# A change to a kernel

A Trainium2 kernel in Tile for eight cores. Each change is traced through the code before it is run; then its result is given, and at the end why.

## The inputs

From the reference program:

~~~python
kernel_name = 'mk_adj_preln_d1_adj_768_a9e594'
def setup_float32(seed: int = 0):
    np.random.seed(seed)
    _w = jnp.asarray
    def _rec_inputs():
        import jax
        import jax.numpy as jnp
        _gk = jax.random.key(0)
        x = -0.0004039 + 1 * jax.random.normal(jax.random.fold_in(_gk, 1), (128, 64, 768), jnp.float32)
        _a = jax.random.bernoulli(jax.random.fold_in(_gk, 2), 0.0625, (128, 64, 64))
        _a = jnp.logical_or(_a, jnp.swapaxes(_a, -1, -2))
        _a = jnp.logical_or(_a, jnp.eye(64, dtype=bool))
        _af = _a.astype(jnp.float32)
        adj = _af
        return x, adj
    x, adj = _rec_inputs()
    def _L0_gnn_setup():
        import jax, jax.numpy as jnp
        import numpy as np
        B, S, H, L = (32, 512, 768, 2)
        def _layer_norm(z, a, b, eps=0.001):
            mu = jnp.mean(z, axis=-1, keepdims=True)
            sigma = jnp.std(z, axis=-1, keepdims=True, ddof=1)
            return (z - mu) / (sigma + eps) * a + b
        key = jax.random.key(0)
        ks = jax.random.split(key, 6)
        hidden_state = jax.random.normal(ks[0], (B, S, H), dtype=jnp.float32)
        adjacency_matrix = (jax.random.uniform(ks[1], (B, S, S)) < 0.2).astype(jnp.float32)
        W_left = 0.05 * jax.random.normal(ks[2], (L, H, H), dtype=jnp.float32)
        W_right = 0.05 * jax.random.normal(ks[3], (L, H, H), dtype=jnp.float32)
        W_lin = 0.05 * jax.random.normal(ks[4], (L, H, H), dtype=jnp.float32)
        b_lin = jnp.zeros((L, H), dtype=jnp.float32)
        ln_a = jnp.ones((L, H), dtype=jnp.float32)
        ln_b = jnp.zeros((L, H), dtype=jnp.float32)
        return {'hidden_state': hidden_state, 'adjacency_matrix': adjacency_matrix, 'W_left': W_left, 'W_right': W_right, 'W_lin': W_lin, 'b_lin': b_lin, 'ln_a': ln_a, 'ln_b': ln_b}
    _L0_gnn_all = _L0_gnn_setup()
    _L0_gnn_in = {k: v for k, v in _L0_gnn_all.items() if k in ('W_left', 'W_right', 'W_lin', 'b_lin', 'ln_a', 'ln_b', )}
    del _L0_gnn_all
    return {
        "x": x,
        "adj": adj,
        "L0_gnn_W_left": _L0_gnn_in["W_left"],
        "L0_gnn_W_right": _L0_gnn_in["W_right"],
        "L0_gnn_W_lin": _L0_gnn_in["W_lin"],
        "L0_gnn_b_lin": _L0_gnn_in["b_lin"],
        "L0_gnn_ln_a": _L0_gnn_in["ln_a"],
        "L0_gnn_ln_b": _L0_gnn_in["ln_b"],
    }
def setup_inputs():
    return {k: jnp.asarray(v).astype(jnp.bfloat16) for k, v in setup_float32(0).items()}
~~~

## The kernel

This version passes the check below.

~~~python
import math
from concourse import bass, mybir
from concourse.libnrt import (
    PhysicalAddress,
    get_dma_mask_from_physical,
    logical_to_physical_core_id,
)
from concourse.masks import make_identity
BF = mybir.dt.bfloat16
F32 = mybir.dt.float32
ACT = mybir.ActivationFunctionType
ALU = mybir.AluOpType
P = 128
D = 768
KC = 6
S = 64
NT = 8
VIA_DRAM = {0, 1, 2, 3}
def input_shard_spec():
    s = ("core_a", "core_b", "hbm")
    return {"x": (s, None, None), "adj": (s, None, None)}
def kernel(tc, ins, outs):
    nc = tc.nc
    x = ins["x"][:, :, :].rearrange("b s d -> (b s) d").rearrange("(t p) d -> p t d", p=P)
    adj = ins["adj"]
    wl_d, wr_d, wn_d = (ins["L0_gnn_" + k] for k in ("W_left", "W_right", "W_lin"))
    b_d, a_d, lb_d = (ins["L0_gnn_" + k] for k in ("b_lin", "ln_a", "ln_b"))
    out_v = (
        outs[0][:, :, :]
        .rearrange("b s d -> (b s) d")
        .rearrange("(r t p) d -> p r t d", r=8, p=P)
    )
    temper = 1.0 / math.sqrt(D)
    with (
        tc.sbuf_pool(name="const", bufs=1) as cp,
        tc.sbuf_pool(name="work", bufs=2) as wp,
        tc.psum_pool(name="pbig", bufs=2) as pbig,
        tc.psum_pool(name="pq", bufs=3) as pq,
        tc.psum_pool(name="pu", bufs=1) as pu,
        tc.tile_pool(name="dram", bufs=1, space=bass.MemoryType.DRAM) as dp,
    ):
        warm = cp.tile([P, 2], F32, name="warm")
        nc.vector.memset(warm[:], 0.0)
        nc.scalar.activation(warm[:], warm[:], ACT.Exp)
        ident = cp.tile([P, P], BF, name="ident")
        make_identity(nc, ident[:])
        half = cp.tile([P, 2], F32, name="half")
        nhalf = cp.tile([P, 2], F32, name="nhalf")
        nc.gpsimd.memset(half[:], 0.5)
        nc.gpsimd.memset(nhalf[:], -0.5)
        xt = cp.tile([P, NT, D], BF, name="xt")
        wq = [cp.tile([P, 2, KC, D], BF, name=f"wq{l}") for l in range(2)]
        wt = [cp.tile([P, KC, D], BF, name=f"wt{l}") for l in range(2)]
        def load_w(dst, src):
            nc.sync.dma_start(out=dst, in_=src.rearrange("(c p) h -> p c h", p=P))
        adj_t = cp.tile([P, 4, P], BF, name="adj_t")
        adj_n = cp.tile([P, NT, S], BF, name="adj_n")
        lnrow = cp.tile([2 * KC, P], BF, name="lnrow")
        bias_bc = cp.tile([P, 2, D], BF, name="bias_bc")
        a1_bc = cp.tile([P, D], BF, name="a1_bc")
        b1_bc = cp.tile([P, D], BF, name="b1_bc")
        def bcast(ap):
            return ap.unsqueeze(0).to_broadcast([P, D])
        nc.sync.dma_start(out=xt[:, 0:2, :], in_=x[:, 0:2, :])
        load_w(wq[0][:, 0], wl_d[0])
        load_w(wq[0][:, 1], wr_d[0])
        adj_r = adj[:, :, :].rearrange("(a m) i j -> a i m j", a=2)
        adj_nr = adj[:, :, :].rearrange("(t a) j i -> a j t i", a=2)
        for a in range(2):
            nc.sync.dma_start(
                out=adj_t[a * S : (a + 1) * S].rearrange("i g (b j) -> i (g b) j", b=2),
                in_=adj_r[a],
            )
        for a in range(2):
            nc.sync.dma_start(out=adj_n[a * S : (a + 1) * S], in_=adj_nr[a])
        wn0 = wp.tile([P, KC, D], BF, name="wn", bufs=1)
        load_w(wn0[:], wn_d[0])
        nc.sync.dma_start(out=xt[:, 2:, :], in_=x[:, 2:, :])
        nc.gpsimd.dma_start(out=bias_bc[:, 0, :], in_=bcast(b_d[0]))
        nc.gpsimd.dma_start(out=lnrow[0:KC], in_=a_d[0].rearrange("(c p) -> c p", p=P))
        nc.gpsimd.dma_start(out=lnrow[KC:], in_=lb_d[0].rearrange("(c p) -> c p", p=P))
        nc.gpsimd.dma_start(out=bias_bc[:, 1, :], in_=bcast(b_d[1]))
        nc.gpsimd.dma_start(out=a1_bc[:], in_=bcast(a_d[1]))
        nc.gpsimd.dma_start(out=b1_bc[:], in_=bcast(lb_d[1]))
        NE = 4
        ets = [cp.tile([P, P], BF, name=f"et{i}") for i in range(NE)]
        hlins = [cp.tile([P, D + 1], BF, name=f"hl{i}") for i in range(4)]
        for t in ets:
            nc.gpsimd.memset(t[:], 0.0)
        for t in hlins:
            nc.gpsimd.memset(t[:, D : D + 1], 1.0)
        flip = [0]
        def evac(out, in_):
            flip[0] ^= 1
            if flip[0]:
                nc.scalar.copy(out, in_)
            else:
                nc.vector.tensor_copy(out, in_)
        def trbank(n):
            pt = pq.tile([P, 512], F32, name="q")
            return pt[:].bitcast(BF)[:, :n]
        def transpose_w(dst, src):
            for hc in range(KC):
                pt = trbank(D)
                for oc in range(KC):
                    nc.tensor.transpose(
                        pt[:, oc * P : (oc + 1) * P], src[:, oc, hc * P : (hc + 1) * P], ident[:]
                    )
                evac(dst[:, hc, :], pt)
        def first_norm(t, hT):
            mv = wp.tile([P, 2], F32, name="mv")
            st = wp.tile([P, 2, 6], F32, name="st")
            for i in range(2):
                nc.vector.bn_stats(st[:, i, :], xt[:, t, i * 384 : (i + 1) * 384])
            nc.vector.bn_aggr(mv[:], st[:])
            rs = wp.tile([P, 1], F32, name="rs")
            nm = wp.tile([P, 1], F32, name="nm")
            nc.vector.tensor_scalar_add(rs[:], mv[:, 1:2], 1e-5)
            nc.gpsimd.tensor_tensor(rs[:], rs[:], nhalf[:, :1], op=ALU.pow)
            nc.vector.scalar_tensor_tensor(
                nm[:], mv[:, 0:1], -1.0, rs[:], op0=ALU.mult, op1=ALU.mult
            )
            h = wp.tile([P, D], BF, name="n", bufs=4)
            nc.scalar.activation(h[:], xt[:, t, :], ACT.Relu, bias=nm[:], scale=rs[:])
            pt = trbank(D)
            for c in range(KC):
                nc.tensor.transpose(pt[:, c * P : (c + 1) * P], h[:, c * P : (c + 1) * P], ident[:])
            evac(hT, pt.rearrange("p (c t) -> p c t", c=KC))
        adjT = cp.tile([P, NT, S], BF, name="adjT")
        mask = cp.tile([P, NT, 2, S], BF, name="mask")
        lnT = cp.tile([P, 2 * KC], F32, name="lnT")
        def masks():
            pt = trbank(4 * P)
            for g in range(4):
                nc.tensor.transpose(pt[:, g * P : (g + 1) * P], adj_t[:, g, :], ident[:])
            nc.vector.tensor_copy(
                adjT[:].rearrange("p (a g) i -> p g a i", a=2),
                pt.rearrange("p (g a i) -> p g a i", g=4, a=2),
            )
            for b in range(2):
                r = slice(b * S, (b + 1) * S)
                nc.gpsimd.affine_select(
                    out=mask[r, :, 0, :], in_=adjT[r], pattern=[[0, NT], [-1, S]],
                    compare_op=ALU.is_ge, fill=0.0, base=0, channel_multiplier=1,
                )
                nc.gpsimd.affine_select(
                    out=mask[r, :, 1, :], in_=adj_n[r], pattern=[[0, NT], [1, S]],
                    compare_op=ALU.is_gt, fill=0.0, base=0, channel_multiplier=-1,
                )
        def lnparams():
            pt = trbank(2 * KC)
            nc.tensor.transpose(pt, lnrow[:], ident[: 2 * KC, : 2 * KC])
            nc.vector.tensor_copy(lnT[:], pt)
        cnt = {"hl": 0, "et": 0}
        def q_of(l, hT):
            q = wp.tile([P, 2 * KC, P], BF, name="q", bufs=4)
            for b in range(3):
                ps = pq.tile([P, 512], F32, name="q")
                for i in range(4):
                    s, m = divmod(b * 4 + i, KC)
                    for k in range(KC):
                        nc.tensor.matmul(
                            ps[:, i * P : (i + 1) * P],
                            wq[l][:, s, k, m * P : (m + 1) * P],
                            hT[:, k, :],
                            start=k == 0,
                            stop=k == KC - 1,
                        )
                evac(q[:, b * 4 : b * 4 + 4, :], ps[:].rearrange("p (c t) -> p c t", c=4))
            return q
        def hlin_of(l, hT):
            ps = pbig.tile([P, 2, 512], F32, name="big")
            for j in range(2):
                for k in range(KC):
                    nc.tensor.matmul(
                        ps[:, j, :384],
                        hT[:, k, :],
                        wt[l][:, k, j * 384 : (j + 1) * 384],
                        start=k == 0,
                        stop=k == KC - 1,
                    )
            ht = hlins[cnt["hl"] % 4]
            cnt["hl"] += 1
            nc.vector.tensor_tensor(
                ht[:, :D].rearrange("p (j o) -> p j o", j=2),
                ps[:, :, :384],
                bias_bc[:, l, :].rearrange("p (j o) -> p j o", j=2),
                op=ALU.add,
            )
            return ht
        def u_of(ts, hTs, qs):
            n = len(ts)
            up = pu.tile([P, 2, 2, S], F32, name="u")
            for i in range(n):
                qv = qs[i][:].rearrange("p (s c) t -> p s c t", s=2)
                for k in range(KC - 1, -1, -1):
                    for a in range(2):
                        c = slice(a * S, (a + 1) * S)
                        nc.tensor.matmul(
                            up[c, i, :, :],
                            hTs[i][:, k, c],
                            qv[:, :, k, c],
                            start=k == KC - 1,
                            stop=k == 0,
                        )
            return up
        def softmax_of(ts, up):
            n = len(ts)
            um = wp.tile([P, 2, 2, S], F32, name="um")
            nc.vector.tensor_tensor(
                um[:, :n], up[:, :n], mask[:, ts[0] : ts[0] + n], op=ALU.mult
            )
            us = wp.tile([P, 2, S], F32, name="us")
            nc.vector.tensor_tensor(us[:, :n], um[:, :n, 0, :], um[:, :n, 1, :], op=ALU.add)
            e = wp.tile([P, 2, S], BF, name="e")
            nc.scalar.activation(e[:, :n], us[:, :n], ACT.Exp, scale=temper)
            res = []
            for i in range(n):
                et = ets[cnt["et"] % NE]
                cnt["et"] += 1
                for a in range(2):
                    r = slice(a * S, (a + 1) * S)
                    nc.vector.tensor_tensor(
                        et[r, a * S : (a + 1) * S], e[r, i], adjT[r, ts[i]], op=ALU.mult
                    )
                res.append(et)
            return res
        def ctx_norm(et, hl):
            mv = wp.tile([P, 2], F32, name="mv")
            sm = wp.tile([P, 1], F32, name="sm")
            ps = pbig.tile([P, 2, 512], F32, name="big")
            st = wp.tile([P, 2, 6], F32, name="st")
            for j in (1, 0):
                nc.tensor.matmul(
                    ps[:, j, : 384 + j],
                    et[:],
                    hl[:, j * 384 : (j + 1) * 384 + j],
                    start=True,
                    stop=True,
                )
            for j in (1, 0):
                nc.vector.bn_stats(st[:, j, :], ps[:, j, :384])
            nc.vector.bn_aggr(mv[:], st[:])
            sg = wp.tile([P, 1], F32, name="sg")
            nc.gpsimd.tensor_tensor(sg[:], mv[:, 1:2], half[:, :1], op=ALU.pow)
            nc.vector.tensor_scalar(
                sm[:], ps[:, 1, 384:385], 1e-10, 1e-3, op0=ALU.add, op1=ALU.mult
            )
            nc.vector.scalar_tensor_tensor(
                sm[:], sg[:], math.sqrt(D / (D - 1)), sm[:], op0=ALU.mult, op1=ALU.add
            )
            rs = wp.tile([P, 1], F32, name="rs")
            nm = wp.tile([P, 1], F32, name="nm")
            nc.vector.reciprocal(rs[:], sm[:])
            nc.vector.scalar_tensor_tensor(
                nm[:], mv[:, 0:1], -1.0, rs[:], op0=ALU.mult, op1=ALU.mult
            )
            nt = wp.tile([P, D], BF, name="n", bufs=4)
            nc.scalar.activation(
                nt[:].rearrange("p (j o) -> p j o", j=2),
                ps[:, :, :384],
                ACT.Identity,
                bias=nm[:],
                scale=rs[:],
            )
            return nt
        def flip_norm(nts, hT2):
            for c0 in range(0, KC, 4):
                nch = min(4, KC - c0)
                pt = trbank(nch * 2 * P)
                for c in range(nch):
                    for i in range(2):
                        nc.tensor.transpose(
                            pt[:, (c * 2 + i) * P : (c * 2 + i + 1) * P],
                            nts[i][:, (c0 + c) * P : (c0 + c + 1) * P],
                            ident[:],
                        )
                for c in range(nch):
                    k = c0 + c
                    nc.scalar.activation(
                        hT2[:, k, :], pt[:, c * 2 * P : (c + 1) * 2 * P], ACT.Relu,
                        bias=lnT[:, KC + k : KC + k + 1], scale=lnT[:, k : k + 1],
                    )
        def final(t, nt):
            o = cp.tile([P, D], BF, name=f"o{t}")
            nc.vector.tensor_tensor(nt[:], nt[:], a1_bc[:], op=ALU.mult)
            nc.vector.tensor_tensor(nt[:], nt[:], b1_bc[:], op=ALU.add)
            nc.vector.scalar_tensor_tensor(
                o[:], nt[:], 0.0, xt[:, t, :], op0=ALU.max, op1=ALU.add
            )
            return o
        hT1 = [wp.tile([P, KC, 2 * P], BF, name="hT", bufs=5) for _ in range(4)]
        def view(hTs, t):
            return hTs[t // 2][:, :, (t % 2) * P : (t % 2 + 1) * P]
        for t in range(2):
            first_norm(t, view(hT1, t))
        hT2 = []
        def layer0(g):
            ts = [2 * g, 2 * g + 1]
            hs = [view(hT1, t) for t in ts]
            qs = [q_of(0, h) for h in hs]
            if g == 0:
                transpose_w(wt[0], wn0)
                masks()
                lnparams()
            up = u_of(ts, hs, qs)
            ets_ = softmax_of(ts, up)
            hls = [hlin_of(0, h) for h in hs]
            if g < 3:
                for t in ts:
                    first_norm(t + 2, view(hT1, t + 2))
            nts = [ctx_norm(ets_[i], hls[i]) for i in range(2)]
            h2 = wp.tile([P, KC, 2 * P], BF, name="hT", bufs=5)
            flip_norm(nts, h2)
            hT2.append(h2)
        for g in range(4):
            layer0(g)
            if g == 0:
                wn1 = wp.tile([P, KC, D], BF, name="wn", bufs=1)
                load_w(wq[1][:, 0], wl_d[1])
                load_w(wq[1][:, 1], wr_d[1])
                load_w(wn1[:], wn_d[1])
            if g == 1:
                transpose_w(wt[1], wn1)
        recv = []
        for t in range(NT):
            if t in VIA_DRAM:
                recv.append(dp.tile([7, P, D], BF, name=f"recv{t}"))
            else:
                recv.append(cp.tile([P, 7, D], BF, name=f"recv{t}"))
        def slot(t, r):
            return recv[t][r] if t in VIA_DRAM else recv[t][:, r, :]
        with tc.collective(
            replica_groups=[list(range(8))],
            shared_outs=[r[:] for r in recv],
            sems=NT,
        ) as cc:
            def send(t, o):
                for arm in tc.SwitchCoreId([mybir.EngineType.Pool, mybir.EngineType.SP], n=256):
                    rank = arm.logical % 8
                    root = logical_to_physical_core_id(arm.logical - rank, arm.node_id_4)
                    if rank == 0:
                        total = 0
                        for r in range(1, 8):
                            src = logical_to_physical_core_id(arm.logical + r, arm.node_id_4)
                            total += bin(get_dma_mask_from_physical(src % 128, root)).count("1")
                        nc.sync.dma_start(out=out_v[:, 0, t, :], in_=o[:])
                        cc.wait_entry_barrier(synchronizes=[recv[t][:]])
                        cc.wait_inc(cc.sems[t], total, acquire=[recv[t][:]])
                        src = recv[t][:].rearrange("r p f -> p r f") if t in VIA_DRAM else recv[t][:]
                        nc.sync.dma_start(out=out_v[:, 1:, t, :], in_=src)
                    else:
                        pa = PhysicalAddress.from_phys(root)
                        cc.remote_dma(
                            slot(t, rank - 1),
                            o[:],
                            remote_sem=cc.sems[t],
                            pid=pa.pnc,
                            routing_id=pa.rid,
                            dma_engine_mask=get_dma_mask_from_physical(int(arm) % 128, root),
                        )
            for ts in [[0, 1], [2, 3], [4, 5], [6], [7]]:
                hs = [view(hT2, t) for t in ts]
                qs = [q_of(1, h) for h in hs]
                up = u_of(ts, hs, qs)
                ets_ = softmax_of(ts, up)
                hls = [hlin_of(1, h) for h in hs]
                nts = [ctx_norm(ets_[i], hls[i]) for i in range(len(ts))]
                for i, t in enumerate(ts):
                    send(t, final(t, nts[i]))
~~~

## The check

Each version is built for the chip and then run in the instruction-level simulator with its race detector on. The run must end, and the outputs must be finite and agree with the reference within bounds. A version can fail by a data race, a semaphore race, a deadlock, NaN or inf, wrong values, a read of memory that it has not written, or a refusal by the build. The simulator fills memory that was never written with NaN and refuses most reads of bytes that still belong to an earlier tile. Tile gives a tile its slot at its first write; tiles of one tag take their slots in the order in which the code first writes them, while other ready work may be reordered; a deadlock over slots is found when the kernel is built.

## Change 1, to the kernel above

~~~diff
--- before.py
+++ after.py
@@ -63,6 +63,7 @@
             return ap.unsqueeze(0).to_broadcast([P, D])
         nc.sync.dma_start(out=xt[:, 0:2, :], in_=x[:, 0:2, :])
         load_w(wq[0][:, 0], wl_d[0])
+        nc.sync.dma_start(out=xt[:, 2:4, :], in_=x[:, 2:4, :])
         load_w(wq[0][:, 1], wr_d[0])
         adj_r = adj[:, :, :].rearrange("(a m) i j -> a i m j", a=2)
         adj_nr = adj[:, :, :].rearrange("(t a) j i -> a j t i", a=2)
@@ -71,11 +72,11 @@
                 out=adj_t[a * S : (a + 1) * S].rearrange("i g (b j) -> i (g b) j", b=2),
                 in_=adj_r[a],
             )
+        wn0 = wp.tile([P, KC, D], BF, name="wn", bufs=1)
+        load_w(wn0[:], wn_d[0])
         for a in range(2):
             nc.sync.dma_start(out=adj_n[a * S : (a + 1) * S], in_=adj_nr[a])
-        wn0 = wp.tile([P, KC, D], BF, name="wn", bufs=1)
-        load_w(wn0[:], wn_d[0])
-        nc.sync.dma_start(out=xt[:, 2:, :], in_=x[:, 2:, :])
+        nc.sync.dma_start(out=xt[:, 4:, :], in_=x[:, 4:, :])
         nc.gpsimd.dma_start(out=bias_bc[:, 0, :], in_=bcast(b_d[0]))
         nc.gpsimd.dma_start(out=lnrow[0:KC], in_=a_d[0].rearrange("(c p) -> c p", p=P))
         nc.gpsimd.dma_start(out=lnrow[KC:], in_=lb_d[0].rearrange("(c p) -> c p", p=P))
@@ -99,15 +100,15 @@
         def trbank(n):
             pt = pq.tile([P, 512], F32, name="q")
             return pt[:].bitcast(BF)[:, :n]
-        def transpose_w(dst, src):
-            for hc in range(KC):
+        def transpose_w(dst, src, rows):
+            for hc in rows:
                 pt = trbank(D)
                 for oc in range(KC):
                     nc.tensor.transpose(
                         pt[:, oc * P : (oc + 1) * P], src[:, oc, hc * P : (hc + 1) * P], ident[:]
                     )
                 evac(dst[:, hc, :], pt)
-        def first_norm(t, hT):
+        def first_norm(t):
             mv = wp.tile([P, 2], F32, name="mv")
             st = wp.tile([P, 2, 6], F32, name="st")
             for i in range(2):
@@ -122,6 +123,8 @@
             )
             h = wp.tile([P, D], BF, name="n", bufs=4)
             nc.scalar.activation(h[:], xt[:, t, :], ACT.Relu, bias=nm[:], scale=rs[:])
+            return h
+        def first_flip(h, hT):
             pt = trbank(D)
             for c in range(KC):
                 nc.tensor.transpose(pt[:, c * P : (c + 1) * P], h[:, c * P : (c + 1) * P], ident[:])
@@ -152,41 +155,45 @@
             nc.tensor.transpose(pt, lnrow[:], ident[: 2 * KC, : 2 * KC])
             nc.vector.tensor_copy(lnT[:], pt)
         cnt = {"hl": 0, "et": 0}
-        def q_of(l, hT):
-            q = wp.tile([P, 2 * KC, P], BF, name="q", bufs=4)
-            for b in range(3):
-                ps = pq.tile([P, 512], F32, name="q")
-                for i in range(4):
-                    s, m = divmod(b * 4 + i, KC)
-                    for k in range(KC):
-                        nc.tensor.matmul(
-                            ps[:, i * P : (i + 1) * P],
-                            wq[l][:, s, k, m * P : (m + 1) * P],
-                            hT[:, k, :],
-                            start=k == 0,
-                            stop=k == KC - 1,
-                        )
-                evac(q[:, b * 4 : b * 4 + 4, :], ps[:].rearrange("p (c t) -> p c t", c=4))
-            return q
-        def hlin_of(l, hT):
-            ps = pbig.tile([P, 2, 512], F32, name="big")
-            for j in range(2):
+        def q_bank(l, hT, q, b):
+            ps = pq.tile([P, 512], F32, name="q")
+            for i in range(4):
+                s, m = divmod(b * 4 + i, KC)
                 for k in range(KC):
                     nc.tensor.matmul(
-                        ps[:, j, :384],
+                        ps[:, i * P : (i + 1) * P],
+                        wq[l][:, s, k, m * P : (m + 1) * P],
                         hT[:, k, :],
-                        wt[l][:, k, j * 384 : (j + 1) * 384],
                         start=k == 0,
                         stop=k == KC - 1,
                     )
+            dst = q[:, b * 4 : b * 4 + 4, :]
+            src = ps[:].rearrange("p (c t) -> p c t", c=4)
+            if l == 0 and b == 1:
+                nc.vector.tensor_copy(dst, src)
+            else:
+                nc.scalar.copy(dst, src)
+        def hlin_half(l, hT, ps, ht, j):
+            for k in range(KC):
+                nc.tensor.matmul(
+                    ps[:, j, :384],
+                    hT[:, k, :],
+                    wt[l][:, k, j * 384 : (j + 1) * 384],
+                    start=k == 0,
+                    stop=k == KC - 1,
+                )
+            r = slice(j * 384, (j + 1) * 384)
+            nc.vector.tensor_tensor(
+                ht[:, r], ps[:, j, :384], bias_bc[:, l, r], op=ALU.add
+            )
+        def hlin_new():
             ht = hlins[cnt["hl"] % 4]
             cnt["hl"] += 1
-            nc.vector.tensor_tensor(
-                ht[:, :D].rearrange("p (j o) -> p j o", j=2),
-                ps[:, :, :384],
-                bias_bc[:, l, :].rearrange("p (j o) -> p j o", j=2),
-                op=ALU.add,
-            )
+            return pbig.tile([P, 2, 512], F32, name="big"), ht
+        def hlin_of(l, hT):
+            ps, ht = hlin_new()
+            for j in range(2):
+                hlin_half(l, hT, ps, ht, j)
             return ht
         def u_of(ts, hTs, qs):
             n = len(ts)
@@ -289,39 +296,10 @@
                 o[:], nt[:], 0.0, xt[:, t, :], op0=ALU.max, op1=ALU.add
             )
             return o
-        hT1 = [wp.tile([P, KC, 2 * P], BF, name="hT", bufs=5) for _ in range(4)]
+        hT1 = [wp.tile([P, KC, 2 * P], BF, name="hT", bufs=6) for _ in range(4)]
+        hT2 = [None] * 4
         def view(hTs, t):
             return hTs[t // 2][:, :, (t % 2) * P : (t % 2 + 1) * P]
-        for t in range(2):
-            first_norm(t, view(hT1, t))
-        hT2 = []
-        def layer0(g):
-            ts = [2 * g, 2 * g + 1]
-            hs = [view(hT1, t) for t in ts]
-            qs = [q_of(0, h) for h in hs]
-            if g == 0:
-                transpose_w(wt[0], wn0)
-                masks()
-                lnparams()
-            up = u_of(ts, hs, qs)
-            ets_ = softmax_of(ts, up)
-            hls = [hlin_of(0, h) for h in hs]
-            if g < 3:
-                for t in ts:
-                    first_norm(t + 2, view(hT1, t + 2))
-            nts = [ctx_norm(ets_[i], hls[i]) for i in range(2)]
-            h2 = wp.tile([P, KC, 2 * P], BF, name="hT", bufs=5)
-            flip_norm(nts, h2)
-            hT2.append(h2)
-        for g in range(4):
-            layer0(g)
-            if g == 0:
-                wn1 = wp.tile([P, KC, D], BF, name="wn", bufs=1)
-                load_w(wq[1][:, 0], wl_d[1])
-                load_w(wq[1][:, 1], wr_d[1])
-                load_w(wn1[:], wn_d[1])
-            if g == 1:
-                transpose_w(wt[1], wn1)
         recv = []
         for t in range(NT):
             if t in VIA_DRAM:
@@ -359,12 +337,65 @@
                             routing_id=pa.rid,
                             dma_engine_mask=get_dma_mask_from_physical(int(arm) % 128, root),
                         )
-            for ts in [[0, 1], [2, 3], [4, 5], [6], [7]]:
-                hs = [view(hT2, t) for t in ts]
-                qs = [q_of(1, h) for h in hs]
-                up = u_of(ts, hs, qs)
-                ets_ = softmax_of(ts, up)
-                hls = [hlin_of(1, h) for h in hs]
+            state = {}
+            def finish_ctx(u):
+                l, ts, hls, ets_ = state[u]
                 nts = [ctx_norm(ets_[i], hls[i]) for i in range(len(ts))]
-                for i, t in enumerate(ts):
-                    send(t, final(t, nts[i]))
+                if l == 1:
+                    for i, t in enumerate(ts):
+                        send(t, final(t, nts[i]))
+                return nts
+            units = [(0, [2 * g, 2 * g + 1]) for g in range(4)]
+            units += [(1, ts) for ts in ([0, 1], [2, 3], [4, 5], [6], [7])]
+            with tc.manual_schedule(engines={mybir.EngineType.PE}):
+                h0 = [first_norm(t) for t in range(2)]
+                for t in range(2):
+                    first_flip(h0[t], view(hT1, t))
+                for ui, (l, ts) in enumerate(units):
+                    n = len(ts)
+                    last = ui == len(units) - 1
+                    hs = [view(hT1 if l == 0 else hT2, t) for t in ts]
+                    qs = [wp.tile([P, 2 * KC, P], BF, name="q", bufs=4) for _ in ts]
+                    if ui == 0:
+                        order = [(i, b) for b in range(3) for i in range(n)]
+                    else:
+                        order = [(i, b) for i in range(n) for b in range(3)]
+                    nts = None
+                    for x_, (i, b) in enumerate(order):
+                        q_bank(l, hs[i], qs[i], b)
+                        if x_ == 0 and ui > 0:
+                            nts = finish_ctx(ui - 1)
+                        if x_ == 4 and 0 < ui <= 4:
+                            hT2[ui - 1] = wp.tile([P, KC, 2 * P], BF, name="hT", bufs=6)
+                            flip_norm(nts, hT2[ui - 1])
+                        if ui == 2:
+                            transpose_w(wt[1], wn1, [x_])
+                    if ui < 3:
+                        h0 = [first_norm(t + 2) for t in ts]
+                    if ui == 0:
+                        transpose_w(wt[0], wn0, range(KC))
+                        masks()
+                        wn1 = wp.tile([P, KC, D], BF, name="wn", bufs=1)
+                        load_w(wn1[:], wn_d[1])
+                        load_w(wq[1][:, 0], wl_d[1])
+                        load_w(wq[1][:, 1], wr_d[1])
+                    if ui == 1:
+                        lnparams()
+                    if last:
+                        ps, ht = hlin_new()
+                        hlin_half(l, hs[0], ps, ht, 1)
+                        up = u_of(ts, hs, qs)
+                        ets_ = softmax_of(ts, up)
+                        hlin_half(l, hs[0], ps, ht, 0)
+                        hls = [ht]
+                    else:
+                        hls = [hlin_of(l, hs[0])]
+                        up = u_of(ts, hs, qs)
+                        ets_ = softmax_of(ts, up)
+                        if n > 1:
+                            hls.append(hlin_of(l, hs[1]))
+                    if ui < 3:
+                        for i, t in enumerate(ts):
+                            first_flip(h0[i], view(hT1, t + 2))
+                    state[ui] = (l, ts, hls, ets_)
+                finish_ctx(len(units) - 1)
~~~

### Trace

**Step 1. The diff, hunk by hunk.**
- Input loads: `xt` arrives in three pieces, 0:2, 2:4 and 4:. The `wn0` load moves ahead of `adj_n`.
- `transpose_w` gains `rows`. `first_norm` returns `h` (tag `n`, 4 slots), and `first_flip` does the transposes into `hT`.
- `q_of` becomes `q_bank`, one `pq` bank per call, evacuated by ScalarE or VectorE.
- `hlin_of` splits into `hlin_new` and `hlin_half`, adding the bias per 384 columns.
- Tag `hT` goes from 5 to 6 slots, and `hT2` becomes a list filled later.
- `layer0` and its loop are removed. Inside the collective, nine units run under `tc.manual_schedule` for PE. `finish_ctx` and `flip_norm` for unit u run inside unit u+1, and `masks`, `lnparams`, `wn1` and the layer 1 loads move.

**Step 2. Input loads.** The pieces 0:2, 2:4 and 4:8 cover all eight tiles of `xt` once. `first_norm(2)` reads `xt[:, 2, :]`, written by the second piece. `wn0` is still created before `transpose_w(wt[0], wn0, range(KC))`. Every byte has a writer earlier in the code.

**Step 3. `q_bank`.** For b=0, i=0..3 gives s=0, m=0..3. For b=1, indices 4..7 give (0,4), (0,5), (1,0), (1,1). For b=2, 8..11 give (1,2)..(1,5). Twelve chunks fill `q[:, 0:12, :]`. Four accumulation groups share a bank, but each finishes its six k steps before the next one starts. The Trainium skill's PSUM page says that `first_mm` clears bits and not data, so finished groups keep their sums. The evacuations read fp32 PSUM and write bf16 SBUF, which both engines may do.

**Step 4. `hlin_half`.** j=0 writes `ps[:, 0, :384]` and `ht[:, 0:384]`; j=1 writes `ps[:, 1, :384]` and `ht[:, 384:768]`. Column 768 keeps its memset 1.0. Each j lies in its own 2 KiB bank of the `big` tile. In the last unit half 1 comes first and half 0 after `softmax_of`; both precede `finish_ctx(8)`. `wt[0]` is filled in unit 0 before `hlin_of(0, ...)`. For layer 1, unit 2 has six (i, b) pairs, so `x_` 0..5 transposes all six rows of `wt[1]`, ahead of its first reader in unit 4. Covered.

**Step 5. Can slots of `n` run out in the fixed PE order?** The prologue makes n0 and n1, read by `first_flip`. Unit 0 makes n2 and n3 (tiles 2 and 3), read by the flips at its end. Unit 1 makes n4 and n5 in `finish_ctx(0)`, in the slots of n0 and n1, whose transposes are already earlier in PE order. `flip_norm` reads them at `x_ == 4`; then n6 and n7 take the slots of n2 and n3, flipped at the end of unit 0. No wait points forward.

**Step 6. Slots of `hT`.** First writes go: hT1[0] in the prologue, hT1[1] at the end of unit 0, hT2[0] in unit 1, hT1[2] at the end of unit 1, hT2[1] in unit 2, hT1[3] at the end of unit 2, hT2[2] in unit 3, hT2[3] in unit 4. The seventh needs hT1[0], last read in unit 0; the eighth needs hT1[1], last read in unit 1. Unit 4 reads hT2[0], and unit 7 reads hT2[3], filled in unit 4. This ordering holds. The `hT1` tiles are created in index order, which is also their write order.

**Step 7. `big`, `q`, `ets`, `hlins`.** Unit 0 writes two `big` tiles for hlin, both drained by VectorE adds. `finish_ctx(0)` takes the two slots again after one q bank, and unit 1's hlin takes them after the ScalarE normalisation. SBUF `q` has four slots for two tiles a unit. Unit 0's `ets` 0 and 1 and `hlins` 0 and 1 are read in unit 1 before unit 2 reuses them; unit 1 writes 2 and 3. PSUM stays at 4 + 3 + 1 = 8 banks. The extra `hT` slot is 3 KiB; the large tiles come to about 192 KB against roughly 208 KiB.

**Step 8. Who writes `lnT`, and when, now that `lnparams` has moved?** The only writer is `nc.vector.tensor_copy(lnT[:], pt)` in `lnparams()`. The only reader is `flip_norm`, with `bias=lnT[:, KC + k : KC + k + 1], scale=lnT[:, k : k + 1]`.

In unit 0, `x_ == 4 and 0 < ui <= 4` is false, so `flip_norm` is not called. The unit calls `masks()` but not `lnparams()`.

In unit 1, n is 2 and `order` has six entries. At x_=0, `nts = finish_ctx(0)`. At x_=4, `x_ == 4 and 0 < ui <= 4` holds, so `hT2[0]` is made and `flip_norm(nts, hT2[0])` is traced. Its ScalarE activations read `lnT` for k=0..5. Only after the whole loop comes `if ui == 1: lnparams()`.

So the first read precedes the only write in code order.

**Step 9. Could scheduling rescue that read?** Dependencies come from the order of accesses in the code. The later `tensor_copy` into `lnT` is a write after those reads, so it must wait for them. PE is also held in code order, so the transpose of `lnrow` comes after the flip transposes of unit 1. No `memset` or DMA touches `lnT`. For hT2[0], scale and bias therefore come from bytes nobody has written. Units 2, 3 and 4 flip after `lnparams()` and are sound. The removed `layer0` called `lnparams()` at g == 0 ahead of its own `flip_norm`, and that ordering went with it.

**Step 10. Remaining places.** `mask` and `adjT` are written in unit 0 before `u_of` and `softmax_of`. `wn1` shares its single slot with `wn0`, whose six rows of transposes come before its load. The `wq[1]` loads precede unit 4. The sends run in tile order 0..7, each tile once: units 4 to 7 are finished in units 5 to 8, and unit 8 by the final `finish_ctx`. The semaphore counts in `send` are untouched.

**Step 11. Weighing.** One fault stands, and it holds on every schedule: `flip_norm` in unit 1 reads `lnT` before `lnparams()` fills it. Since Tile places a tile at its first write, the build may object to an unplaced tile; otherwise the simulator would meet never-written bytes holding NaN. Both are the same unwritten read, ahead of any output comparison. The forecast is a read of memory that was never written.

Verdict before the run: it reads memory that it has not written, or goes out of bounds (chance of passing: 3 in 100).

### Result

The version read memory that it had not written, or went out of bounds.

~~~text
concourse.bass_interp.WorkerFailure: Worker process crashed during simulation: 1 (exit code 1), 2 (exit code 1), 3 (exit code 1), 4 (exit code 1), 5 (exit code 1), 6 (exit code 1), 7 (exit code 1), 8 (exit code 1)
Worker 1 raised RuntimeError: Attempt to read data for sbuf tensor lnT_169 (id: 32) accessed memory that's uninitialized
(The other workers' errors are in this exception's `raised`, and on stderr.)
~~~

## Trying a fix

Step 8 found this fault. The message's `lnT_169` is `lnT`: `flip_norm(nts, hT2[0])` in unit 1 reads it before `lnparams()` writes it, because the change put that call under `if ui == 1:`. The repair must place the write ahead of unit 1's loop; unit 0 does so.

~~~diff
--- before.py
+++ after.py
@@ -380,5 +380,5 @@
                         load_w(wq[1][:, 0], wl_d[1])
                         load_w(wq[1][:, 1], wr_d[1])
-                    if ui == 1:
+                    if ui == 0:
                         lnparams()
                     if last:
~~~

With `lnparams()` in unit 0, the copy into `lnT` precedes every `flip_norm` read, and Tile makes those reads wait for it. The transpose of `lnrow` follows `masks()` in PE order and takes one `pq` bank that its own copy frees, so no wait points forward and no space is added. The remaining risk is a race under the fixed PE order, hidden by the first fault; the recount of slots in steps 5 to 7 found no slot cycle. Chance of passing: 90 in 100.

The patched version passed the check.

The run confirms that the write of `lnT` under `ui == 0` serves all the flips; a chip did not run the patched version. The patch cures the fault and gives up only the deferral of `lnparams()` to unit 1. The try's "must place the write ahead of unit 1's loop" is too strict: a place inside that loop before the flip at `x_ == 4` also precedes the first read.

## Why change 1 failed

The deciding rule is one of program order: a read is served only by a write that the code issues earlier, and a write issued later has to wait for that read. Before the change `layer0` called `lnparams()` at `g == 0`, ahead of its own `flip_norm`.

A chip would be harmed too (not run): no instruction fills the tile first, so `hT2[0]` would get scale and bias from whatever bytes lie there.

The trace in hindsight. The forecast was right. Steps 8 and 9 decided it, and both hold: the first finds the order of the two calls, the second rules out a rescue by scheduling.

Recounting gives 4 + 3 + 1 = 8 PSUM banks, about 192 thousand bytes of SBUF, and the same `n` and `hT` slot orders.

Step 11 left two ways of meeting the fault open. The result settles this: the build let the tile through, and the simulator refused the read. The patched version keeps the slots, split halves and send order of steps 3 to 7 and 10, so the check accepts them together.

To carry over. When a change moves a one-time setup call or its consumer, run the first unit that consumes by hand and check that the setup's write stands earlier in the code than the first read, including reads inside the loop that precedes it.
